# A change to a kernel

A Trainium2 kernel in raw Bass. Each change is traced through the code before it is run; then its result is given, and at the end why.

## The inputs

From the reference program:

~~~python
kernel_name = 'mk_conv_seq_d1_conv_nchw128_1a1f66'
_drawn_inputs = setup_inputs
def setup_inputs(seed: int = 0):
    np.random.seed(seed)
    _w = jnp.asarray
    def _rec_inputs():
        import jax
        import jax.numpy as jnp
        _gk = jax.random.key(seed)
        x = -0.0003957 + 1 * jax.random.normal(jax.random.fold_in(_gk, 1), (32, 128, 56, 56), jnp.float32)
        return x
    x = _rec_inputs()
    def _L0_conv_setup():
        import jax, jax.numpy as jnp
        import numpy as np
        POOL_K = 8
        THRESH = 0.05
        EPS = 1e-05
        def _round_ste(x):
            return x + jax.lax.stop_gradient(jnp.round(x) - x)
        def _quant_act_uint(x, scale, bits):
            n = 2.0 ** bits - 1.0
            return jnp.clip(_round_ste(x / scale), 0.0, n) * scale
        def _quant_weight_per_oc(w, bits):
            n = 2.0 ** (bits - 1) - 1.0
            s = jnp.max(jnp.abs(w), axis=(1, 2, 3), keepdims=True) / n
            return jnp.clip(_round_ste(w / s), -n, n) * s
        def _conv(x, w):
            return jax.lax.conv_general_dilated(x, w, window_strides=(1, 1), padding=((1, 1), (1, 1)), dimension_numbers=('NCHW', 'OIHW', 'NCHW'))
        def _predictor_mask(x):
            B, C, H, W = x.shape
            pooled = x.reshape(B, C, H // POOL_K, POOL_K, W // POOL_K, POOL_K).mean(axis=(3, 5))
            m = pooled >= THRESH
            m = jnp.repeat(jnp.repeat(m, POOL_K, axis=2), POOL_K, axis=3)
            return jax.lax.stop_gradient(m)
        key = jax.random.key(seed)
        k1, k2, k3 = jax.random.split(key, 3)
        x = jax.random.normal(k1, (32, 128, 56, 56), jnp.float32)
        w_high = jax.random.normal(k2, (128, 128, 3, 3), jnp.float32) * 0.05
        w_low = jax.random.normal(k3, (128, 128, 3, 3), jnp.float32) * 0.05
        return {'x': x, 'w_high': w_high, 'w_low': w_low, 'act_scale_high': jnp.float32(0.02), 'act_scale_low': jnp.float32(0.04)}
    _L0_conv_all = _L0_conv_setup()
    _L0_conv_in = {k: v for k, v in _L0_conv_all.items() if k in ('w_high', 'w_low', 'act_scale_high', 'act_scale_low', )}
    del _L0_conv_all
    return {
        "x": x,
        "L0_conv_w_high": _L0_conv_in["w_high"],
        "L0_conv_w_low": _L0_conv_in["w_low"],
        "L0_conv_act_scale_high": _L0_conv_in["act_scale_high"],
        "L0_conv_act_scale_low": _L0_conv_in["act_scale_low"],
    }
def setup_inputs(seed=0):
    import zlib
    import numpy as np
    out = dict(_drawn_inputs(seed))
    spreads = {}
    factors = {}
    for name, (base, spread) in spreads.items():
        noise = np.random.default_rng([zlib.crc32(name.encode()), seed]).standard_normal(out[name].shape)
        drawn = base * np.exp(spread * noise) if base else spread * noise
        out[name] = jnp.asarray(drawn.astype(out[name].dtype))
    for name, factor in factors.items():
        out[name] = (out[name] * factor).astype(out[name].dtype)
    return out
~~~

## The kernel

This version passes the check below.

~~~python
from contextlib import ExitStack
import concourse.bass as bass
from concourse import mybir
ALU = mybir.AluOpType
ACT = mybir.ActivationFunctionType
AX = mybir.AxisListType
F32 = mybir.dt.float32
F16 = mybir.dt.float16
I16 = mybir.dt.int16
U8 = mybir.dt.uint8
POOL = 8
THRESH = 0.05
EPS = 1e-5
TAPS = 9
BITS = {"h": (8, 8), "l": (4, 4)}
def conv_program(nc, x, w_high, w_low, scale_high, scale_low, y):
    B, C, H, W = x.shape
    OC = w_high.shape[0]
    P = 128
    assert C == P and OC == P and H == 56 and W % POOL == 0 and B % 2 == 0 and B >= 6
    BY, BX = H // POOL, W // POOL
    HW = H * W
    ROWS = POOL
    N = ROWS * W
    assert N <= 512
    PITCH = W + 2
    PLANE = (H + 2) * PITCH + 4
    PAIRS = 4
    BANDS = (("direct", 16), ("winograd", 0), ("direct", 40), ("winograd", 24), ("direct", 48))
    WINO = [row for kind, row in BANDS if kind == "winograd"]
    NW = len(WINO)
    WSTEP = (WINO[1] - WINO[0]) * PITCH
    UNITS = [(row, j) for kind, row in BANDS for j in ((None,) if kind == "direct" else range(4))]
    NU = len(UNITS)
    FIRST_STORE = 24
    FIRST_APPLY = 4
    POOL_PARTS = ((0, 1), (1, 2), (2, 3), (3, BY))
    HALVED = BY - 3
    EXTRA = 2 * 3
    MATS = TAPS + EXTRA
    BORDERS = 2 * 6
    xd = x.rearrange("b c h w -> b c (h w)")
    yd = y.rearrange("b c h w -> b c (h w)")
    with ExitStack() as ctx:
        def sb(name, shape, dt):
            return ctx.enter_context(nc.sbuf_tensor(name, shape, dt))
        def sem(name):
            return ctx.enter_context(nc.semaphore(name))
        psum = ctx.enter_context(nc.psum_tensor("psum", [P, 2 * PAIRS, 512], F32))
        xbuf = [sb(f"xbuf{p}", [P, HW], F32) for p in range(2)]
        ybuf = [sb(f"ybuf{p}", [P, HW], F32) for p in range(2)]
        rounded = {k: sb(f"rounded_{k}", [P, HW], t) for k, t in (("h", U8), ("l", I16))}
        clipped = {k: sb(f"clipped_{k}", [P, HW], F16) for k in "hl"}
        plane = {k: [sb(f"plane_{k}{p}", [P, PLANE], F16) for p in range(2)] for k in "hl"}
        v03 = {k: [sb(f"v03_{k}{p}", [P, NW, (2 * ROWS + 1) * PITCH + 4], F16) for p in range(2)] for k in "hl"}
        v1 = {k: [sb(f"v1_{k}{p}", [P, NW, ROWS * PITCH + 4], F16) for p in range(2)] for k in "hl"}
        v2 = {k: [sb(f"v2_{k}{p}", [P, NW, ROWS * PITCH + 4], F16) for p in range(2)] for k in "hl"}
        half_sum = sb("half_sum", [P, HALVED, POOL // 2 * W], F32)
        pooled = sb("pooled", [P, BY * BX], F32)
        chosen = {k: sb(f"chosen_{k}", [P, BY * BX], F16) for k in "hl"}
        mask = {k: sb(f"mask_{k}", [P, BY, W], F16) for k in "hl"}
        parts = [sb(f"parts{w}", [P, 4, N], F32) for w in range(NW)]
        sums = [sb(f"sums{w}", [P, 2, N], F32) for w in range(NW)]
        PART_AT = (0, 2, 3, 1)
        wraw = {k: sb(f"wraw_{k}", [P, TAPS, C], F32) for k in "hl"}
        wint = {k: sb(f"wint_{k}", [P, TAPS, C], I16) for k in "hl"}
        wq = {k: sb(f"wq_{k}", [P, MATS, C], F16) for k in "hl"}
        half_g = sb("half_g", [P, TAPS, C], F16)
        half_g02 = sb("half_g02", [P, 3, C], F16)
        wT = {k: sb(f"wT_{k}", [P, MATS, OC], F16) for k in "hl"}
        ident = sb("ident", [P, P], F16)
        zero = sb("zero", [P, 1], F16)
        warm = sb("warm", [P, 1], F16)
        act_scale = {k: sb(f"act_scale_{k}", [P, 1], F32) for k in "hl"}
        inv_act = {k: sb(f"inv_act_{k}", [P, 1], F32) for k in "hl"}
        eps_int = {k: sb(f"eps_int_{k}", [P, 1], I16) for k in "hl"}
        q_eps = {k: sb(f"q_eps_{k}", [P, 1], F32) for k in "hl"}
        neg_q_eps = {k: sb(f"neg_q_eps_{k}", [P, 1], F32) for k in "hl"}
        w_max = {k: sb(f"w_max_{k}", [P, 1], F32) for k in "hl"}
        w_scale = {k: sb(f"w_scale_{k}", [P, 1], F32) for k in "hl"}
        w_inv = {k: sb(f"w_inv_{k}", [P, 1], F32) for k in "hl"}
        ones = sb("ones", [P, 1], F16)
        out_scale = {k: sb(f"out_scale_{k}", [P, 1], F32) for k in "hl"}
        neg_out_scale = {k: sb(f"neg_out_scale_{k}", [P, 1], F32) for k in "hl"}
        bias_part = {k: sb(f"bias_part_{k}", [P, 1], F32) for k in "hl"}
        bias = sb("bias", [P, 1], F32)
        s_scales = sem("scales_loaded")
        s_w = {k: sem(f"w_loaded_{k}") for k in "hl"}
        s_ident = sem("ident_ready")
        s_chain = {e: sem(f"setup_chain_{e}") for e in ("vector", "gpsimd")}
        s_w_inv = {k: sem(f"w_inv_ready_{k}") for k in "hl"}
        s_act = sem("act_scales_ready")
        s_border = [sem(f"borders_ready{p}") for p in range(2)]
        s_w_sum = {k: sem(f"w_sum_ready_{k}") for k in "hl"}
        s_out_scales = sem("out_scales_ready")
        s_wq = {k: sem(f"wq_ready_{k}") for k in "hl"}
        s_wt = {k: sem(f"w_transposed_{k}") for k in "hl"}
        s_wT = {k: sem(f"wT_ready_{k}") for k in "hl"}
        s_x = [sem(f"x_loaded{p}") for p in range(2)]
        s_half = sem("half_sums_ready")
        s_pooled = sem("x_pooled")
        s_chosen = sem("blocks_chosen")
        s_mask = sem("masks_ready")
        s_round = {k: sem(f"rounded_ready_{k}") for k in "hl"}
        s_clip = {k: sem(f"clipped_ready_{k}") for k in "hl"}
        s_plane = {k: sem(f"plane_ready_{k}") for k in "hl"}
        s_v = {k: sem(f"v_ready_{k}") for k in "hl"}
        s_high = sem("high_product")
        s_low = sem("low_product")
        s_part = sem("high_scaled")
        s_both = sem("both_scaled")
        s_sums = sem("sums_ready")
        s_merged = sem("band_merged")
        s_last_sums = sem("last_sums_ready")
        s_last_merged = sem("last_band_merged")
        s_stored = [sem(f"y_stored{p}") for p in range(2)]
        block = ctx.enter_context(nc.Block())
        def rows(buf, at, count, step=1):
            return buf[:, at:at + count * step * PITCH].rearrange("p (h s w) -> p h s w", s=step, w=PITCH)[:, :, 0, 0:W]
        def moving(k, p, row, j, t):
            if j is None:
                return rows(plane[k][p], (row + t // 3) * PITCH + 1 + t % 3, ROWS)
            w = WINO.index(row)
            if j in (1, 2):
                return rows((v1, v2)[j - 1][k][p][:, w, :], 1 + t, ROWS)
            return rows(v03[k][p][:, w, :], (j // 3) * PITCH + 1 + t, ROWS, 2)
        def stationary(k, j, t):
            if j is None:
                return wT[k][:, t, :]
            return wT[k][:, {0: 0, 1: TAPS, 2: TAPS + 3, 3: 6}[j] + t, :]
        def first_image(n):
            return isinstance(n, int) and n == 0
        def early(n):
            return isinstance(n, int) and n < 2
        def loaded(i):
            return 16 * i + 16
        def over_images(eng, body):
            body(0, 0, 2)
            body(0, 1, 2)
            with eng.Fori(1, B // 2 - 1) as i:
                body(i, 0, 2)
                body(i, 1, 2)
            body(B // 2 - 1, 0, 1)
            body(B // 2 - 1, 1, 0)
        TURN_BANK = {"h": 2 * PAIRS - 4, "l": 2 * PAIRS - 2}
        w_sum = {k: psum[:, TURN_BANK[k] + 1, 500:501] for k in "hl"}
        def setup_link(eng, name):
            count = [0]
            def link(ins):
                count[0] += 1
                ins.then_inc(s_chain[name], 1)
                eng.wait_ge(s_chain[name], count[0])
            return link
        def integer_weights(eng, ops, link, k):
            top = 2.0 ** (BITS[k][1] - 1) - 1.0
            eng.wait_ge(s_w_inv[k], 1)
            link(ops.tensor_scalar(wint[k][:, :, :], wraw[k][:, :, :], w_inv[k][:, 0:1], 1.0, ALU.mult, ALU.mult))
            ops.tensor_scalar(wq[k][:, 0:TAPS, :], wint[k][:, :, :], top, -top,
                              ALU.min, ALU.max).then_inc(s_wq[k], 1)
            eng.wait_ge(s_wq[k], 1)
            if k == "l":
                eng.wait_ge(s_wq["h"], 3)
            link(ops.tensor_scalar(half_g[:, :, :], wq[k][:, 0:TAPS, :], 0.5, 1.0, ALU.mult, ALU.mult))
            link(ops.tensor_tensor(half_g02[:, :, :], half_g[:, 0:3, :], half_g[:, 6:9, :], ALU.add))
            for m, op in enumerate((ALU.add, ALU.subtract)):
                at = TAPS + 3 * m
                ops.tensor_tensor(wq[k][:, at:at + 3, :], half_g02[:, :, :], half_g[:, 3:6, :], op
                                  ).then_inc(s_wq[k], 1)
        def merge(eng, ops, p, w, summed, summed_count, merged):
            for e, op in enumerate((ALU.add, ALU.subtract)):
                ops.tensor_tensor(sums[w][:, e, :], parts[w][:, PART_AT[1], :], parts[w][:, PART_AT[2], :], op
                                  ).then_inc(summed, 1)
            eng.wait_ge(summed, summed_count)
            out = ybuf[p][:, WINO[w] * W:(WINO[w] + 2 * ROWS) * W]
            ops.tensor_tensor(out.rearrange("p (h e w) -> p e h w", e=2, w=W),
                              parts[w][:, 0:2, :].rearrange("p e (h w) -> p e h w", w=W),
                              sums[w][:, :, :].rearrange("p e (h w) -> p e h w", w=W), ALU.add
                              ).then_inc(merged, 1)
        @block.sync
        def _(sp):
            for k, scale in (("h", scale_high), ("l", scale_low)):
                sp.dma_start(act_scale[k][:, :], scale.to_broadcast([P, 1])).then_inc(s_scales, 16)
            for k, w in (("h", w_high), ("l", w_low)):
                sp.dma_start(wraw[k][:, :, :], w).then_inc(s_w[k], 16)
            for p in range(2):
                sp.dma_start(xbuf[p][:, :], xd[p, :, :]).then_inc(s_x[p], 16)
            def load(i, p):
                n = 2 * (i - 1) + p
                sp.wait_ge(s_pooled, held(i, len(POOL_PARTS) * (n + 1)))
                sp.wait_ge(s_round["l"], held(i, 2 * n + 2))
                sp.wait_ge(s_round["h"], held(i, 2 * n + 2))
                sp.dma_start(xbuf[p][:, :], xd[bass.ds(2 * i + p, 1), :, :].rearrange("b c n -> (b c) n")
                             ).then_inc(s_x[p], 16)
            def held(i, value):
                return value if isinstance(i, int) else sp.snap(value)
            def step(i, p, ahead, last=False):
                n = 2 * i + p
                cut = FIRST_STORE * W
                all_units, all_bands = held(i, n * NU + NU), held(i, n * NW + NW)
                sp.wait_ge(s_merged, n * NW + 1)
                sp.dma_start(yd[bass.ds(n, 1), :, 0:cut].rearrange("b c n -> (b c) n"),
                             ybuf[p][:, 0:cut]).then_inc(s_stored[p], 16)
                if ahead:
                    load(i + 1 + p, 1 - p)
                if not last:
                    sp.wait_ge(s_merged, all_bands)
                    sp.wait_ge(s_both, all_units)
                    sp.dma_start(yd[bass.ds(n, 1), :, cut:HW].rearrange("b c n -> (b c) n"),
                                 ybuf[p][:, cut:HW]).then_inc(s_stored[p], 16)
                else:
                    tail = BANDS[-1][1] * W
                    sp.wait_ge(s_last_merged, 1)
                    sp.dma_start(yd[n, :, cut:tail], ybuf[p][:, cut:tail]).then_inc(s_stored[p], 16)
                    sp.wait_ge(s_both, all_units)
                    sp.dma_start(yd[n, :, tail:HW], ybuf[p][:, tail:HW]).then_inc(s_stored[p], 16)
            load(1, 0)
            with sp.Fori(0, B // 2 - 2) as i:
                step(i, 0, True)
                step(i, 1, True)
            step(B // 2 - 2, 0, True)
            step(B // 2 - 2, 1, False)
            step(B // 2 - 1, 0, False)
            step(B // 2 - 1, 1, False, last=True)
            sp.wait_ge(s_stored[0], 32 * (B // 2))
            sp.wait_ge(s_stored[1], 32 * (B // 2) + 16)
        @block.gpsimd
        def _(pool):
            nc.gpsimd.memset(zero[:, :], 0.0).then_inc(s_ident, 1)
            nc.gpsimd.memset(ones[:, :], 1.0).then_inc(s_ident, 1)
            nc.gpsimd.memset(ident[:, :], 0.0).then_inc(s_ident, 1)
            pool.wait_ge(s_ident, 3)
            nc.gpsimd.affine_select(out=ident[:, :], in_=ident[:, :], compare_op=ALU.not_equal, fill=1.0,
                                    base=0, pattern=[[-1, P]], channel_multiplier=1).then_inc(s_ident, 1)
            pool.wait_ge(s_act, 1)
            def borders(p):
                for k in "hl":
                    top = plane[k][p][:, 0:PITCH + 2]
                    sides = plane[k][p][:, 2 * PITCH:(H + 1) * PITCH].rearrange("p (h w) -> p h w", w=PITCH)[:, :, 0:2]
                    bottom = plane[k][p][:, (H + 1) * PITCH:PLANE]
                    for part in (top, sides, bottom):
                        shape = list(part.shape)
                        src = zero[:, :].to_broadcast(shape) if len(shape) == 2 else \
                            zero[:, :].unsqueeze(2).to_broadcast(shape)
                        nc.gpsimd.tensor_scalar(part, src, neg_q_eps[k][:, 0:1], 1.0, ALU.add, ALU.mult
                                                ).then_inc(s_border[p], 1)
                    for buf, at in ((v03, 2 * ROWS * PITCH), (v2, ROWS * PITCH)):
                        nc.gpsimd.memset(buf[k][p][:, :, at:at + 2], 0.0).then_inc(s_border[p], 1)
                    closing = v1[k][p][:, :, ROWS * PITCH:ROWS * PITCH + 2]
                    nc.gpsimd.tensor_scalar(closing, zero[:, :].unsqueeze(2).to_broadcast(list(closing.shape)),
                                            neg_q_eps[k][:, 0:1], 2.0, ALU.add, ALU.mult).then_inc(s_border[p], 1)
            def half_sums(i, p):
                n = 2 * i + p
                pool.wait_ge(s_x[p], loaded(i))
                if not first_image(n):
                    pool.wait_ge(s_pooled, len(POOL_PARTS) * n)
                halves = xbuf[p][:, (BY - HALVED) * POOL * W:HW].rearrange("p (a y w) -> p a y w", a=HALVED, y=2)
                nc.gpsimd.tensor_tensor(half_sum[:, :, :], halves[:, :, 0, :], halves[:, :, 1, :], ALU.add
                                        ).then_inc(s_half, 1)
            def merge_band(n, p, w):
                pool.wait_ge(s_both, n * NU + UNITS.index((WINO[w], 3)) + 1)
                if not first_image(n):
                    pool.wait_ge(s_merged, (n - 1) * NW + w + 1)
                merge(pool, nc.gpsimd, p, w, s_sums, 2 * (n * NW + w + 1), s_merged)
            borders(0)
            half_sums(0, 0)
            integer_weights(pool, nc.gpsimd, setup_link(pool, "gpsimd"), "l")
            borders(1)
            half_sums(0, 1)
            def body(i, p, after):
                n = 2 * i + p
                if not early(n):
                    pool.wait_ge(s_stored[p], 32 * i)
                merge_band(n, p, 0)
                if after == 2:
                    half_sums(i + 1, p)
                if after:
                    merge_band(n, p, 1)
            over_images(pool, body)
        @block.tensor
        def _(pe):
            pe.wait_ge(s_ident, 4)
            def turn_weights(k):
                pe.wait_ge(s_wq[k], 3)
                for t in range(MATS):
                    bank = psum[:, TURN_BANK[k] + t // 8, :].bitcast(F16)
                    last = nc.tensor.transpose(bank[:, (t % 8) * OC:(t % 8 + 1) * OC], wq[k][:, t, :], ident[:, :])
                    if t == 7 or t == MATS - 1:
                        last.then_inc(s_wt[k], 1)
            def sum_weights(k):
                pe.wait_ge(s_wT[k], 2)
                for t in range(TAPS):
                    last = nc.tensor.matmul(w_sum[k], wT[k][:, t, :], ones[:, :], start=(t == 0), stop=(t == TAPS - 1))
                last.then_inc(s_w_sum[k], 1)
            turn_weights("h")
            sum_weights("h")
            turn_weights("l")
            sum_weights("l")
            def body(i, p, _):
                n = 2 * i + p
                for u, (row, j) in enumerate(UNITS):
                    pair = u % PAIRS
                    back = PAIRS if u >= PAIRS else NU - max(c for c in range(NU) if c % PAIRS == pair) + u
                    if u >= PAIRS or not first_image(n):
                        pe.wait_ge(s_both, n * NU + u - back + 1)
                    if first_image(n) and 2 * pair >= min(TURN_BANK.values()):
                        pe.wait_ge(s_out_scales, 1)
                    for k, done in (("h", s_high), ("l", s_low)):
                        if u == 0:
                            if early(n):
                                pe.wait_ge(s_border[p], BORDERS)
                            pe.wait_ge(s_plane[k], 2 * n + 2)
                        if j == 0 and row == WINO[0]:
                            pe.wait_ge(s_v[k], 3 * n + 3)
                        count = TAPS if j is None else 3
                        for t in range(count):
                            last = nc.tensor.matmul(psum[:, 2 * pair + (k == "l"), 0:N], stationary(k, j, t),
                                                    moving(k, p, row, j, t), start=(t == 0), stop=(t == count - 1))
                        last.then_inc(done, 1)
            over_images(pe, body)
        @block.scalar
        def _(act):
            def cut(part):
                at = FIRST_APPLY * POOL * W
                return slice(0, at) if part == 0 else slice(at, HW)
            def quantise(k, i, p, part):
                n = 2 * i + p
                if part == 0:
                    act.wait_ge(s_x[p], loaded(i))
                    if not first_image(n):
                        act.wait_ge(s_clip[k], 2 * n)
                nc.scalar.activation(rounded[k][:, cut(part)], xbuf[p][:, cut(part)], ACT.Relu,
                                     scale=inv_act[k][:, 0:1]).then_inc(s_round[k], 1)
            def shift_high(n, part):
                act.wait_ge(s_round["h"], 2 * n + part + 1)
                if part == 0 and not first_image(n):
                    act.wait_ge(s_plane["h"], 2 * n)
                nc.scalar.activation(clipped["h"][:, cut(part)], rounded["h"][:, cut(part)], ACT.Identity,
                                     bias=neg_q_eps["h"][:, 0:1]).then_inc(s_clip["h"], 1)
            def masks(n):
                act.wait_ge(s_chosen, 2 * n + 2)
                for k in "hl":
                    if not first_image(n):
                        act.wait_ge(s_plane[k], 2 * n)
                    nc.scalar.copy(mask[k][:, :, :].rearrange("p a (b x) -> p (a b) x", x=POOL),
                                   chosen[k][:, :].unsqueeze(2).to_broadcast([P, BY * BX, POOL])
                                   ).then_inc(s_mask, 1)
            def turned_weights(k):
                for m, (t0, t1) in enumerate(((0, 8), (8, MATS))):
                    act.wait_ge(s_wt[k], m + 1)
                    bank = psum[:, TURN_BANK[k] + m, :].bitcast(F16)
                    nc.scalar.copy(wT[k][:, t0:t1, :], bank[:, 0:(t1 - t0) * OC].rearrange("p (t o) -> p t o", o=OC)
                                   ).then_inc(s_wT[k], 1)
            act.wait_ge(s_ident, 3)
            nc.scalar.activation(warm[:, :], zero[:, :], ACT.Relu)
            act.wait_ge(s_act, 1)
            turned_weights("h")
            for part in range(2):
                quantise("h", 0, 0, part)
            masks(0)
            for part in range(2):
                shift_high(0, part)
            turned_weights("l")
            for part in range(2):
                quantise("l", 0, 1, part)
            act.wait_ge(s_out_scales, 1)
            def next_image(u, i, p):
                if u == 0:
                    masks(2 * i + p)
                    quantise("h", i, p, 0)
                    quantise("h", i, p, 1)
                if u == 3:
                    shift_high(2 * i + p, 0)
                if u == 5:
                    shift_high(2 * i + p, 1)
            def second_next_image(u, i, p):
                if u == 8:
                    quantise("l", i, p, 0)
                if u == 10:
                    quantise("l", i, p, 1)
            def body(i, p, after):
                n = 2 * i + p
                for u, (row, j) in enumerate(UNITS):
                    if after:
                        next_image(u, i + p, 1 - p)
                    if after == 2:
                        second_next_image(u, i + 1, p)
                    if u == 0 and not early(n):
                        act.wait_ge(s_stored[p], 32 * i)
                    if j == 0 and not first_image(n):
                        act.wait_ge(s_merged, (n - 1) * NW + WINO.index(row) + 1)
                    dst = ybuf[p][:, row * W:row * W + N] if j is None else parts[WINO.index(row)][:, PART_AT[j], :]
                    act.wait_ge(s_high, n * NU + u + 1)
                    nc.scalar.activation(dst, psum[:, 2 * (u % PAIRS), 0:N], ACT.Identity,
                                         bias=0.0 if j in (1, 2) else bias[:, 0:1],
                                         scale=(neg_out_scale if j == 3 else out_scale)["h"][:, 0:1]
                                         ).then_inc(s_part, 1)
            over_images(act, body)
        @block.vector
        def _(dve):
            link = setup_link(dve, "vector")
            dve.wait_ge(s_scales, 32)
            for k in "hl":
                top = 2.0 ** BITS[k][0] - 1.0
                link(nc.vector.reciprocal(inv_act[k][:, :], act_scale[k][:, :]))
                link(nc.vector.tensor_scalar(eps_int[k][:, :], inv_act[k][:, :], EPS, 0.0, ALU.mult, ALU.max))
                link(nc.vector.tensor_scalar(q_eps[k][:, :], eps_int[k][:, :], top, None, ALU.min))
                last = nc.vector.tensor_scalar(neg_q_eps[k][:, :], q_eps[k][:, :], -1.0, None, ALU.mult)
                if k == "h":
                    link(last)
                else:
                    last.then_inc(s_act, 1)
            def weight_scales(k):
                dve.wait_ge(s_w[k], 16)
                link(nc.vector.tensor_reduce(w_max[k][:, :], wraw[k][:, :, :].rearrange("p t c -> p (t c)"), AX.X,
                                             ALU.max, apply_absolute_value=True))
                link(nc.vector.tensor_scalar(w_scale[k][:, :], w_max[k][:, :], 1.0 / (2.0 ** (BITS[k][1] - 1) - 1.0),
                                             None, ALU.mult))
                nc.vector.reciprocal(w_inv[k][:, :], w_scale[k][:, :]).then_inc(s_w_inv[k], 1)
            def output_scales(k):
                link(nc.vector.tensor_tensor(out_scale[k][:, :], w_scale[k][:, :], act_scale[k][:, :], ALU.mult))
                link(nc.vector.tensor_scalar(neg_out_scale[k][:, :], out_scale[k][:, :], -1.0, None, ALU.mult))
                dve.wait_ge(s_w_sum[k], 1)
                link(nc.vector.tensor_tensor(bias_part[k][:, :], w_sum[k], q_eps[k][:, :], ALU.mult))
                link(nc.vector.tensor_tensor(bias_part[k][:, :], bias_part[k][:, :], out_scale[k][:, :], ALU.mult))
            def pool_image(i, p, part):
                a0, a1 = POOL_PARTS[part]
                if part == 0:
                    dve.wait_ge(s_x[p], loaded(i))
                if a1 == BY:
                    dve.wait_ge(s_half, 2 * i + p + 1)
                    blocks = half_sum[:, :, :].rearrange("p a (y b x) -> p a b y x", b=BX, x=POOL)
                else:
                    blocks = xbuf[p][:, a0 * POOL * W:a1 * POOL * W].rearrange(
                        "p (a y b x) -> p a b y x", y=POOL, b=BX, x=POOL)
                nc.vector.tensor_reduce(pooled[:, a0 * BX:a1 * BX].rearrange("p (a b) -> p a b", b=BX), blocks,
                                        AX.XY, ALU.add).then_inc(s_pooled, 1)
            def choose(n):
                dve.wait_ge(s_pooled, len(POOL_PARTS) * (n + 1))
                if not first_image(n):
                    dve.wait_ge(s_mask, 2 * n)
                for k, op in (("h", ALU.is_ge), ("l", ALU.is_lt)):
                    nc.vector.tensor_scalar(chosen[k][:, :], pooled[:, :], 1.0 / POOL ** 2, THRESH, ALU.mult, op
                                            ).then_inc(s_chosen, 1)
            def clip_low(n):
                dve.wait_ge(s_round["l"], 2 * n + 2)
                nc.vector.tensor_scalar(clipped["l"][:, :], rounded["l"][:, :], 2.0 ** BITS["l"][0] - 1.0,
                                        q_eps["l"][:, 0:1], ALU.min, ALU.subtract).then_inc(s_clip["l"], 2)
            def apply_mask(k, n, p, part):
                a0, a1 = ((0, FIRST_APPLY), (FIRST_APPLY, BY))[part]
                if part == 0:
                    dve.wait_ge(s_clip[k], 2 * n + 2)
                    dve.wait_ge(s_mask, 2 * n + 2)
                    if not early(n):
                        dve.wait_ge(s_low, (n - 1) * NU)
                inside = rows(plane[k][p], PITCH + 2 + a0 * POOL * PITCH, (a1 - a0) * POOL)
                nc.vector.tensor_tensor(
                    inside.rearrange("p (a y) w -> p a y w", y=POOL),
                    clipped[k][:, a0 * POOL * W:a1 * POOL * W].rearrange("p (a y w) -> p a y w", y=POOL, w=W),
                    mask[k][:, a0:a1, :].unsqueeze(2).to_broadcast([P, a1 - a0, POOL, W]),
                    ALU.mult).then_inc(s_plane[k], 1)
            def transform(k, n, p, which):
                dve.wait_ge(s_plane[k], 2 * n + 2)
                def source(r, count, step):
                    flat = plane[k][p][:, :]
                    at = (WINO[0] + r) * PITCH
                    if step == 1:
                        return bass.AP(flat.tensor, flat.offset + at, [list(flat.ap[0]), [WSTEP, NW], [1, count * PITCH]])
                    return bass.AP(flat.tensor, flat.offset + at,
                                   [list(flat.ap[0]), [WSTEP, NW], [step * PITCH, count], [1, PITCH]])
                if which == 0:
                    nc.vector.tensor_tensor(v03[k][p][:, :, 0:2 * ROWS * PITCH], source(0, 2 * ROWS, 1),
                                            source(2, 2 * ROWS, 1), ALU.subtract).then_inc(s_v[k], 1)
                else:
                    dst, op = ((v1, ALU.add), (v2, ALU.subtract))[which - 1]
                    nc.vector.tensor_tensor(
                        dst[k][p][:, :, 0:ROWS * PITCH].rearrange("p b (h w) -> p b h w", w=PITCH),
                        source(2, ROWS, 2), source(1, ROWS, 2), op).then_inc(s_v[k], 1)
            weight_scales("h")
            integer_weights(dve, nc.vector, link, "h")
            weight_scales("l")
            for part in range(len(POOL_PARTS)):
                pool_image(0, 0, part)
            choose(0)
            nc.vector.tensor_scalar(rounded["l"][:, :], xbuf[0][:, :], inv_act["l"][:, 0:1], 0.0, ALU.mult, ALU.max
                                    ).then_inc(s_round["l"], 2)
            clip_low(0)
            for k in "hl":
                for part in range(2):
                    apply_mask(k, 0, 0, part)
            dve.wait_ge(s_border[0], BORDERS)
            for k in "hl":
                for which in range(3):
                    transform(k, 0, 0, which)
            for k in "hl":
                output_scales(k)
            nc.vector.tensor_tensor(bias[:, :], bias_part["h"][:, :], bias_part["l"][:, :], ALU.add
                                    ).then_inc(s_out_scales, 1)
            for part in range(len(POOL_PARTS)):
                pool_image(0, 1, part)
            choose(1)
            def next_image(u, i, p):
                m = 2 * i + p
                if u == 0:
                    clip_low(m)
                    apply_mask("l", m, p, 0)
                    apply_mask("l", m, p, 1)
                if u in (1, 2):
                    transform("l", m, p, u)
                if u == 5:
                    apply_mask("h", m, p, 0)
                    apply_mask("h", m, p, 1)
                    transform("h", m, p, 0)
                if u in (6, 7):
                    transform("h", m, p, u - 5)
                if u == 10:
                    transform("l", m, p, 0)
            def second_next_image(u, i, p):
                if u in (3, 4):
                    pool_image(i, p, u - 3)
                if u in (8, 9):
                    pool_image(i, p, u - 6)
                if u == 10:
                    choose(2 * i + p)
            def body(i, p, after):
                n = 2 * i + p
                for u, (row, j) in enumerate(UNITS):
                    if after == 2:
                        second_next_image(u, i + 1, p)
                    if after:
                        next_image(u, i + p, 1 - p)
                    dve.wait_ge(s_low, n * NU + u + 1)
                    dve.wait_ge(s_part, n * NU + u + 1)
                    part = ybuf[p][:, row * W:row * W + N] if j is None else parts[WINO.index(row)][:, PART_AT[j], :]
                    nc.vector.scalar_tensor_tensor(part, psum[:, 2 * (u % PAIRS) + 1, 0:N],
                                                   (neg_out_scale if j == 3 else out_scale)["l"][:, 0:1],
                                                   part, ALU.mult, ALU.add).then_inc(s_both, 1)
                    if not after and (row, j) == (WINO[-1], 3):
                        merge_last(n, p)
            def merge_last(n, p):
                w = NW - 1
                dve.wait_ge(s_both, n * NU + UNITS.index((WINO[w], 3)) + 1)
                dve.wait_ge(s_merged, (n - 1) * NW + w + 1)
                merge(dve, nc.vector, p, w, s_last_sums, 2, s_last_merged)
            over_images(dve, body)
def kernel(x, L0_conv_w_high, L0_conv_w_low, L0_conv_act_scale_high, L0_conv_act_scale_low):
    import numpy as np
    import concourse.bacc as bacc
    from concourse.bass_utils import run_bass_kernel_spmd
    nc = bacc.Bacc("TRN2", target_bir_lowering=False, num_devices=1)
    arrays, args = {}, []
    for name, a in (("x", x), ("w_high", L0_conv_w_high), ("w_low", L0_conv_w_low),
                    ("act_scale_high", L0_conv_act_scale_high), ("act_scale_low", L0_conv_act_scale_low)):
        if a.ndim == 4 and name != "x":
            a = np.transpose(a, (0, 2, 3, 1)).reshape(a.shape[0], TAPS, a.shape[1])
        a = np.ascontiguousarray(a)
        if a.ndim < 2:
            a = a.reshape(1, 1)
        arrays[name] = a
        args.append(nc.dram_tensor(name, a.shape, mybir.dt.from_np(a.dtype), kind="ExternalInput").ap())
    b, _, h, w = arrays["x"].shape
    y = nc.dram_tensor("y", (b, arrays["w_high"].shape[0], h, w), F32, kind="ExternalOutput").ap()
    conv_program(nc, *args, y)
    result = run_bass_kernel_spmd(nc, [arrays], core_ids=[0])
    return result.results[0]["y"]
~~~

## The check

Each version is built for the chip and then run in the instruction-level simulator with its race detector on. The run must end, and the outputs must be finite and agree with the reference within bounds. A version can fail by a data race, a semaphore race, a deadlock, NaN or inf, wrong values, a read of memory that it has not written, or a refusal by the build. The simulator fills memory that was never written with NaN and refuses most reads of bytes that still belong to an earlier tile.

## Change 1, to the kernel above

~~~diff
--- before.py
+++ after.py
@@ -34,8 +34,6 @@
     NU = len(UNITS)
     FIRST_STORE = 24
     FIRST_APPLY = 4
-    POOL_PARTS = ((0, 1), (1, 2), (2, 3), (3, BY))
-    HALVED = BY - 3
     EXTRA = 2 * 3
     MATS = TAPS + EXTRA
     BORDERS = 2 * 6
@@ -55,7 +53,6 @@
         v03 = {k: [sb(f"v03_{k}{p}", [P, NW, (2 * ROWS + 1) * PITCH + 4], F16) for p in range(2)] for k in "hl"}
         v1 = {k: [sb(f"v1_{k}{p}", [P, NW, ROWS * PITCH + 4], F16) for p in range(2)] for k in "hl"}
         v2 = {k: [sb(f"v2_{k}{p}", [P, NW, ROWS * PITCH + 4], F16) for p in range(2)] for k in "hl"}
-        half_sum = sb("half_sum", [P, HALVED, POOL // 2 * W], F32)
         pooled = sb("pooled", [P, BY * BX], F32)
         chosen = {k: sb(f"chosen_{k}", [P, BY * BX], F16) for k in "hl"}
         mask = {k: sb(f"mask_{k}", [P, BY, W], F16) for k in "hl"}
@@ -97,7 +94,6 @@
         s_wt = {k: sem(f"w_transposed_{k}") for k in "hl"}
         s_wT = {k: sem(f"wT_ready_{k}") for k in "hl"}
         s_x = [sem(f"x_loaded{p}") for p in range(2)]
-        s_half = sem("half_sums_ready")
         s_pooled = sem("x_pooled")
         s_chosen = sem("blocks_chosen")
         s_mask = sem("masks_ready")
@@ -186,41 +182,42 @@
                 sp.dma_start(xbuf[p][:, :], xd[p, :, :]).then_inc(s_x[p], 16)
             def load(i, p):
                 n = 2 * (i - 1) + p
-                sp.wait_ge(s_pooled, held(i, len(POOL_PARTS) * (n + 1)))
+                sp.wait_ge(s_pooled, held(i, BY * (n + 1)))
                 sp.wait_ge(s_round["l"], held(i, 2 * n + 2))
                 sp.wait_ge(s_round["h"], held(i, 2 * n + 2))
                 sp.dma_start(xbuf[p][:, :], xd[bass.ds(2 * i + p, 1), :, :].rearrange("b c n -> (b c) n")
                              ).then_inc(s_x[p], 16)
             def held(i, value):
                 return value if isinstance(i, int) else sp.snap(value)
-            def step(i, p, ahead, last=False):
-                n = 2 * i + p
-                cut = FIRST_STORE * W
-                all_units, all_bands = held(i, n * NU + NU), held(i, n * NW + NW)
+            cut = FIRST_STORE * W
+            def first_rows(i, p):
+                n = 2 * i + p
                 sp.wait_ge(s_merged, n * NW + 1)
                 sp.dma_start(yd[bass.ds(n, 1), :, 0:cut].rearrange("b c n -> (b c) n"),
                              ybuf[p][:, 0:cut]).then_inc(s_stored[p], 16)
+            def other_rows(i, p):
+                n = 2 * i + p
+                sp.wait_ge(s_merged, n * NW + NW)
+                sp.dma_start(yd[bass.ds(n, 1), :, cut:HW].rearrange("b c n -> (b c) n"),
+                             ybuf[p][:, cut:HW]).then_inc(s_stored[p], 16)
+            def step(i, p, ahead=True):
                 if ahead:
                     load(i + 1 + p, 1 - p)
-                if not last:
-                    sp.wait_ge(s_merged, all_bands)
-                    sp.wait_ge(s_both, all_units)
-                    sp.dma_start(yd[bass.ds(n, 1), :, cut:HW].rearrange("b c n -> (b c) n"),
-                                 ybuf[p][:, cut:HW]).then_inc(s_stored[p], 16)
-                else:
-                    tail = BANDS[-1][1] * W
-                    sp.wait_ge(s_last_merged, 1)
-                    sp.dma_start(yd[n, :, cut:tail], ybuf[p][:, cut:tail]).then_inc(s_stored[p], 16)
-                    sp.wait_ge(s_both, all_units)
-                    sp.dma_start(yd[n, :, tail:HW], ybuf[p][:, tail:HW]).then_inc(s_stored[p], 16)
+                first_rows(i, p)
+                other_rows(i, p)
             load(1, 0)
             with sp.Fori(0, B // 2 - 2) as i:
-                step(i, 0, True)
-                step(i, 1, True)
-            step(B // 2 - 2, 0, True)
-            step(B // 2 - 2, 1, False)
-            step(B // 2 - 1, 0, False)
-            step(B // 2 - 1, 1, False, last=True)
+                step(i, 0)
+                step(i, 1)
+            step(B // 2 - 2, 0)
+            step(B // 2 - 2, 1, ahead=False)
+            step(B // 2 - 1, 0, ahead=False)
+            first_rows(B // 2 - 1, 1)
+            tail = BANDS[-1][1] * W
+            sp.wait_ge(s_last_merged, 1)
+            sp.dma_start(yd[B - 1, :, cut:tail], ybuf[1][:, cut:tail]).then_inc(s_stored[1], 16)
+            sp.wait_ge(s_both, B * NU)
+            sp.dma_start(yd[B - 1, :, tail:HW], ybuf[1][:, tail:HW]).then_inc(s_stored[1], 16)
             sp.wait_ge(s_stored[0], 32 * (B // 2))
             sp.wait_ge(s_stored[1], 32 * (B // 2) + 16)
         @block.gpsimd
@@ -248,33 +245,22 @@
                     closing = v1[k][p][:, :, ROWS * PITCH:ROWS * PITCH + 2]
                     nc.gpsimd.tensor_scalar(closing, zero[:, :].unsqueeze(2).to_broadcast(list(closing.shape)),
                                             neg_q_eps[k][:, 0:1], 2.0, ALU.add, ALU.mult).then_inc(s_border[p], 1)
-            def half_sums(i, p):
-                n = 2 * i + p
-                pool.wait_ge(s_x[p], loaded(i))
-                if not first_image(n):
-                    pool.wait_ge(s_pooled, len(POOL_PARTS) * n)
-                halves = xbuf[p][:, (BY - HALVED) * POOL * W:HW].rearrange("p (a y w) -> p a y w", a=HALVED, y=2)
-                nc.gpsimd.tensor_tensor(half_sum[:, :, :], halves[:, :, 0, :], halves[:, :, 1, :], ALU.add
-                                        ).then_inc(s_half, 1)
             def merge_band(n, p, w):
-                pool.wait_ge(s_both, n * NU + UNITS.index((WINO[w], 3)) + 1)
                 if not first_image(n):
                     pool.wait_ge(s_merged, (n - 1) * NW + w + 1)
                 merge(pool, nc.gpsimd, p, w, s_sums, 2 * (n * NW + w + 1), s_merged)
             borders(0)
-            half_sums(0, 0)
             integer_weights(pool, nc.gpsimd, setup_link(pool, "gpsimd"), "l")
             borders(1)
-            half_sums(0, 1)
             def body(i, p, after):
                 n = 2 * i + p
+                pool.wait_ge(s_both, n * NU + 1)
+                if not first_image(n):
+                    merge_band(n - 1, 1 - p, 1)
+                pool.wait_ge(s_both, n * NU + UNITS.index((WINO[1], 0)))
                 if not early(n):
                     pool.wait_ge(s_stored[p], 32 * i)
                 merge_band(n, p, 0)
-                if after == 2:
-                    half_sums(i + 1, p)
-                if after:
-                    merge_band(n, p, 1)
             over_images(pool, body)
         @block.tensor
         def _(pe):
@@ -422,20 +408,15 @@
                 dve.wait_ge(s_w_sum[k], 1)
                 link(nc.vector.tensor_tensor(bias_part[k][:, :], w_sum[k], q_eps[k][:, :], ALU.mult))
                 link(nc.vector.tensor_tensor(bias_part[k][:, :], bias_part[k][:, :], out_scale[k][:, :], ALU.mult))
-            def pool_image(i, p, part):
-                a0, a1 = POOL_PARTS[part]
-                if part == 0:
+            def pool_image(i, p, a0, a1):
+                if a0 == 0:
                     dve.wait_ge(s_x[p], loaded(i))
-                if a1 == BY:
-                    dve.wait_ge(s_half, 2 * i + p + 1)
-                    blocks = half_sum[:, :, :].rearrange("p a (y b x) -> p a b y x", b=BX, x=POOL)
-                else:
-                    blocks = xbuf[p][:, a0 * POOL * W:a1 * POOL * W].rearrange(
-                        "p (a y b x) -> p a b y x", y=POOL, b=BX, x=POOL)
-                nc.vector.tensor_reduce(pooled[:, a0 * BX:a1 * BX].rearrange("p (a b) -> p a b", b=BX), blocks,
-                                        AX.XY, ALU.add).then_inc(s_pooled, 1)
+                nc.vector.tensor_reduce(
+                    pooled[:, a0 * BX:a1 * BX].rearrange("p (a b) -> p a b", b=BX),
+                    xbuf[p][:, a0 * POOL * W:a1 * POOL * W].rearrange("p (a y b x) -> p a b y x", y=POOL, b=BX, x=POOL),
+                    AX.XY, ALU.add).then_inc(s_pooled, a1 - a0)
             def choose(n):
-                dve.wait_ge(s_pooled, len(POOL_PARTS) * (n + 1))
+                dve.wait_ge(s_pooled, BY * (n + 1))
                 if not first_image(n):
                     dve.wait_ge(s_mask, 2 * n)
                 for k, op in (("h", ALU.is_ge), ("l", ALU.is_lt)):
@@ -478,8 +459,7 @@
             weight_scales("h")
             integer_weights(dve, nc.vector, link, "h")
             weight_scales("l")
-            for part in range(len(POOL_PARTS)):
-                pool_image(0, 0, part)
+            pool_image(0, 0, 0, BY)
             choose(0)
             nc.vector.tensor_scalar(rounded["l"][:, :], xbuf[0][:, :], inv_act["l"][:, 0:1], 0.0, ALU.mult, ALU.max
                                     ).then_inc(s_round["l"], 2)
@@ -495,8 +475,7 @@
                 output_scales(k)
             nc.vector.tensor_tensor(bias[:, :], bias_part["h"][:, :], bias_part["l"][:, :], ALU.add
                                     ).then_inc(s_out_scales, 1)
-            for part in range(len(POOL_PARTS)):
-                pool_image(0, 1, part)
+            pool_image(0, 1, 0, BY)
             choose(1)
             def next_image(u, i, p):
                 m = 2 * i + p
@@ -504,22 +483,21 @@
                     clip_low(m)
                     apply_mask("l", m, p, 0)
                     apply_mask("l", m, p, 1)
-                if u in (1, 2):
-                    transform("l", m, p, u)
                 if u == 5:
                     apply_mask("h", m, p, 0)
                     apply_mask("h", m, p, 1)
+                    transform("l", m, p, 0)
+                if u == 10:
                     transform("h", m, p, 0)
-                if u in (6, 7):
-                    transform("h", m, p, u - 5)
-                if u == 10:
-                    transform("l", m, p, 0)
+                    for k in "hl":
+                        transform(k, m, p, 1)
+                        transform(k, m, p, 2)
             def second_next_image(u, i, p):
-                if u in (3, 4):
-                    pool_image(i, p, u - 3)
-                if u in (8, 9):
-                    pool_image(i, p, u - 6)
-                if u == 10:
+                if 1 <= u <= 4:
+                    pool_image(i, p, u - 1, u)
+                if 6 <= u <= 8:
+                    pool_image(i, p, u - 2, u - 1)
+                if u == 9:
                     choose(2 * i + p)
             def body(i, p, after):
                 n = 2 * i + p
~~~

### Trace

1. Hunks in order.
 - Constants: `POOL_PARTS` and `HALVED` go.
 - Buffers: `half_sum` goes.
 - Semaphores: `s_half` goes.
 - sync: `load` counts `s_pooled` in `BY` per image. `step` becomes load, `first_rows`, `other_rows`, and the `s_both` wait before the second store goes. The last image's stores are written out.
 - gpsimd: `half_sums` and its three uses go. `merge_band` loses its `s_both` wait. Band 1 of image n-1 is merged in the body of image n.
 - vector: `pool_image` reduces straight from `xbuf`, with `s_pooled` raised by a1-a0. `choose` waits for `BY * (n + 1)`. Setup pools each image in one instruction.
 - vector loop: the transforms move to u=5 and u=10, pooling to u=1..4 and 6..8, `choose` to u=9.

2. Numbers: UNITS are 0 (row 16), 1-4 (band 0), 5 (row 40), 6-9 (band 24), 10 (row 48). NU=11, NW=2, B=32, BY=7.

3. Pooling operand. `xbuf` viewed "p a b y x" has a=7 (step 448), b=7 (8), y=8 (56), x=8 (1), which is four free dims. The removed `half_sum` view with a=4 (step 224), b=7, y=4, x=8 also had four unmergeable free dims, and `AX.XY` folds y and x in both. The output is 7 by 7 and the reduced block is 64 elements, matching `1.0 / POOL ** 2`. An increment of 7 has the same form as the kept `.then_inc(s_round["l"], 2)`. The operand is legal and the value right.

4. Pool counts. In the body of n, u=1..4 pool strips 0..3 of image n+2, and u=6,7,8 pool 4,5,6. That makes seven increments, so `choose(n+2)` at u=9 sees 7(n+3). Setup gives 7 and 14. Is `pooled` overwritten at u=1 while `choose(n+1)` may still read it? At u=0 `apply_mask("l", n+1, ...)` waits for `s_mask` at 2(n+1)+2, which ACT raises only after `act.wait_ge(s_chosen, 2 * n + 2)`. That wait closes it.

5. Merge order. For n=0 Pool waits `s_both` 1, then 6 (units 0..5), so band 0's parts are complete, and merges it. For n=1 it waits 12, merges band 1 of image 0 (`s_sums` 4, `s_merged` 2), waits 17, then band 0 of image 1 (`s_sums` 6, `s_merged` 3). In the last body, n=31, it merges band 1 of image 30 (`s_merged` 62), then band 0 (63). `merge_last` waits for (31-1)*2+2 = 62, which is reached after unit 0 of image 31. ACT, before unit 6 of image n, waits for 2n, which Pool reaches after unit 0 of image n. There is no cycle.

6. Is `ybuf[1-p]` safe for the late band 1 merge? Pool waited for `s_stored` of that buffer in the body of n-1, before band 0, and no store of that half goes out before `s_merged` 2(n-1)+2. That closes it.

7. Stores. `first_rows` needs rows 0..23, units 0..4; Pool's wait for 11n+6 precedes the merge that makes `s_merged` 2n+1. `other_rows` needs units 5..10; band 1 of n is merged after `s_both` reaches 11(n+1)+1, which covers unit 10 through Pool. So the dropped `s_both` wait is implied. The last image waits for `s_last_merged` and `B * NU`. Final counts are 16 images x 32 = 512, and 512+16 for parity 1; both are met.

8. Sync deadlock? `step` n loads image n+3, waiting for image n+1 pooled and quantised, the latest of these being `quantise("h")` at u=0 of ACT's body n. It follows `other_rows(n-1)`, which needs unit 0 of image n. Unit 0 of n needs stores of n-2, already issued in step n-2. DVE in the body of n needs image n+2 at u=1; that load is in step n-1, before that step's stores and after `other_rows(n-2)`, which needs only unit 0 of n-1. No cycle; image 2 comes from `load(1, 0)` before the loop.

9. Transforms. Each image gets l0 at u=5, then h0, l1, l2, h1, h2 at u=10: three per k, so `s_v` reaches 3n+3 before PE's unit 1 of the next image. Buffer reuse: the target of parity 1-p was last read by PE in image n-1, and DVE has waited for every `s_low` of that image. This closes.

10. Now the waits that went with the removed blocks. `half_sums(0, 1)` stood after `borders(1)` on Pool and raised `s_half` to 2; the old `pool_image(0, 1, 3)` did `dve.wait_ge(s_half, 2 * i + p + 1)`, that is 2. Besides the half sums, what did this order? On Pool, `half_sums(0, 1)` followed the twelve instructions of `borders(1)`. So DVE learned from that count that Pool had reached past them.

11. Does DVE read what `borders(1)` writes? In body 0, u=5 calls `transform("l", 1, 1, 0)`, whose `source(0, 2 * ROWS, 1)` reads `plane["l"][1]` from element 0 for 16*58 elements in each band. `top` is `plane[k][p][:, 0:PITCH + 2]`, elements 0..59; `sides` are the first two elements of each row from 2*PITCH. DVE's own `apply_mask` writes only from PITCH+2, 56 per row. So the first transform reads 0..59 and the side pairs, which only Pool writes.

12. Does another wait order them? `transform` waits only for `s_plane`, raised by DVE itself. DVE waits `s_border[0]` in setup, and `s_border[1]` nowhere. PE waits `s_border[1]` only at u=0 of image 1. Indirect paths up to u=5 of image 0:
 - `s_low`: PE's image 0 waited `s_border[0]`, `s_plane`, `s_v`, `s_out_scales`, `s_both`.
 - `s_wq["l"]` reaches 3 from `integer_weights`, which stands before `borders(1)` on Pool.
 - `s_part`: ACT in image 0 skips `s_merged`, as it is guarded by `not first_image(n)`.
 - `s_x` for image 2: SP waited `s_pooled` and `s_round`, from DVE and ACT.
 - `s_mask` and `s_clip`: ACT again, from DVE's `s_chosen` and `s_act`.
 - `s_merged` is raised by Pool after `borders(1)`, but DVE waits on it only in `merge_last`.
 None carries Pool past `borders(1)`. The u=10 transforms of image 1, four of them reading side pairs and h0 also the top, lack it too.

13. Would a NaN come first? Pool starts `borders(1)` after its last weight instruction, while DVE still has PE's transposes and weight sums of "l", the output scales, a whole 3136-element pooling and five units to pass. The border writes are small, so the bytes are probably there in time. The values are likely right; what is missing is the order.

14. Weighing: pooling, merging, stores and loads hold together. The removed `s_half` wait was the only thing ordering Pool's border writes of `plane[..][1]` before DVE's transforms of image 1. The Trainium skill's architecture page says engines run in parallel and synchronise only through semaphores, so write and read are unordered on every schedule. Forecast: the race detector reports a data race on `plane_l1`; unwritten bytes are the less likely symptom.

Verdict before the run: it fails with a data race (chance of passing: 5 in 100).

### Result

The version failed with a data race.

~~~text
RaceCondition: Single-core race (core 0)
READ(plane_l1) without proper synchronization with prior op WRITE(plane_l1) which is Pool instruction #34, but this READ is only synchronized with Pool instructions through #27.
Prior Instruction I-209 :  PL TensorScalarPtr out=[dt.float16@plane_l1_set:[[3368, 128], [1, 60]]] in=[dt.float16@zero_set:[[1, 128], [0, 60]], dt.float32@neg_q_eps_l_set:[[1, 128], [1, 1]], 1] op0=AluOpType.add reverse0=False op1=AluOpType.mult reverse1=False apply_transpose=False is_tensor_scalar_addr=False is_scalar_tensor_tensor=False is_tensor_tensor_scan=False negate_second_output=False  update:S[borders_ready1]++1
Current Instruction I-1663 : DVE TensorTensor wait:S[plane_ready_l]>=4 out=[dt.float16@v03_l1_set:[[1980, 128], [990, 2], [1, 928]]] in=[dt.float16@plane_l1_set:[[3368, 128], [1392, 2], [1, 928]], dt.float16@plane_l1_set+116:[[3368, 128], [1392, 2], [1, 928]]] op=AluOpType.subtract  update:S[v_ready_l]++1
~~~

## Trying a fix

Steps 10 to 12 found this: I-209, Pool #34, is `top` of `plane_l1` in `borders(1)`, the seventh border write; #27 fits the last weight instruction before it. I-1663 is `transform("l", 1, 1, 0)`. DVE needs `s_border[1]` at 12 once, before any transform of parity 1.

~~~diff
--- before.py
+++ after.py
@@ -478,4 +478,5 @@
             pool_image(0, 1, 0, BY)
             choose(1)
+            dve.wait_ge(s_border[1], BORDERS)
             def next_image(u, i, p):
                 m = 2 * i + p
~~~

`borders(1)` raises `s_border[1]` exactly twelve times, so the wait covers tops, sides and bottoms of both planes of parity 1 for every later transform. Pool reaches them needing only `s_w_inv["l"]`, `s_wq["h"]` and `s_act`, all raised by DVE earlier, so no cycle arises. Merge order, pool counts and stores recount correctly. What remains is a second race hidden behind this early one, which looks unlikely. Chance of passing: 92 in 100.

The patched version passed the check.

The run confirms that one `s_border[1]` wait at 12 after `choose(1)` orders `borders(1)` before DVE's transforms; the patched version was not run on a chip. The forecast's "needing only" is false: Pool also waits for `s_ident`, `s_wq["l"]` and its own chain, all raised by Pool. It cures the fault and keeps the change. It gives up overlap of `borders(1)` with units 0 to 4 of image 0 on DVE; before u=5's `transform` would also do.

## Why change 1 failed

The deciding rule comes from the message and from the Trainium skill's architecture page: engines run in parallel and synchronise only through semaphores. Before the change, the wait for the half sums of image 1 protected these border reads, because Pool computed those sums after its border writes. On a chip nothing orders the two either, so with a late Pool DVE could read border bytes that are not yet written. No run shown here tests that, and the long DVE work before the read probably hides it.

The trace in hindsight. Steps 10 to 12 decided it.

Step 9 says "Each image gets l0 at u=5, then h0, l1, l2, h1, h2 at u=10"; image 0 gets its six transforms in setup. The order it gives for u=10 is also wrong: `for k in "hl"` issues h1, h2 before l1, l2, so the order is h0, h1, h2, l1, l2. Step 12 says "h0 also the top", but the other four read the top as well: `source(1, ROWS, 2)` starts at `PITCH`, so band 0 takes elements 58 and 59. Step 12 also says of `s_clip` "ACT again", which holds for `s_clip["h"]` only: `s_clip["l"]` is raised by DVE itself in `clip_low`. None of these slips affects the finding; `s_v` still reaches 3 for each k.

The patched version settles, for the simulator, the doubts over the pooling operand, the moved merges and the dropped `s_both` wait, all of which it keeps.

To carry over. When a change removes a wait, list every earlier read and write that it also ordered, on the signalling engine and on the engines that this one had waited for. Check that each conflicting later access is still ordered after them, for example by a direct wait or by a chain of waits through other engines.
